# A change to a kernel

A Trainium2 kernel in raw Bass. Each change is traced through the code before it is run; then its result is given, and at the end why.

## The inputs

From the reference program:

~~~python
kernel_name = 'mk_decoder_postln_d2_seqx_r4_b11fa6'
~~~

The reference program's inputs, by name, type and shape:

~~~text
x: float32 [8, 512, 256]
ctx_1024: float32 [8, 512, 256]
mask_BxSxS2_bk1: bool [8, 512, 512]
L0_attn_norm_weight: float32 [256]
L0_attn_router_w: float32 [8, 256]
L0_attn_router_b: float32 [8]
L0_attn_w_hg: float32 [8, 512, 256]
L0_attn_w_out: float32 [8, 256, 256]
L0_xattn_Wq: float32 [256, 256]
L0_xattn_bq: float32 [256]
L0_xattn_Wk: float32 [256, 256]
L0_xattn_bk: float32 [256]
L0_xattn_Wv: float32 [256, 256]
L0_xattn_bv: float32 [256]
L0_xattn_Wo: float32 [256, 256]
L0_xattn_bo: float32 [256]
L0_ffn_Wr: float32 [256, 8]
L0_ffn_norm_w: float32 [8, 256]
L0_ffn_Wg: float32 [8, 256, 512]
L0_ffn_Wu: float32 [8, 256, 512]
L0_ffn_Wd: float32 [8, 512, 256]
L0_ffn_f_norm: float32 [256]
L0_ffn_fWg: float32 [256, 128]
L0_ffn_fWu: float32 [256, 128]
L0_ffn_fWd: float32 [128, 256]
L1_attn_Wq: float32 [256, 64]
L1_attn_Wk: float32 [256, 64]
L1_attn_Wv: float32 [256, 64]
L1_attn_Wo: float32 [64, 256]
L1_attn_bo: float32 [256]
L1_attn_Wg: float32 [256, 1]
L1_attn_bg: float32 [1]
L1_attn_decay_param: float32 [1]
L1_xattn_Wq: float32 [256, 256]
L1_xattn_bq: float32 [256]
L1_xattn_Wk: float32 [256, 256]
L1_xattn_bk: float32 [256]
L1_xattn_Wv: float32 [256, 256]
L1_xattn_bv: float32 [256]
L1_xattn_Wo: float32 [256, 256]
L1_xattn_bo: float32 [256]
L1_ffn_gate_w: float32 [256, 8]
L1_ffn_gate_b: float32 [8]
L1_ffn_expert_w: float32 [8, 256, 256]
L1_ffn_expert_b: float32 [8, 256]
~~~

## The kernel

This version passes the check below. Parts that the changes do not touch are left out, as marked.

~~~python
import math
from contextlib import ExitStack
import concourse.bass as bass
from concourse import mybir
F32 = mybir.dt.float32
BF16 = mybir.dt.bfloat16
U8 = mybir.dt.uint8
U32 = mybir.dt.uint32
ALU = mybir.AluOpType
ACT = mybir.ActivationFunctionType
AX = mybir.AxisListType
P = 128
B = 8
S = 512
D = 256
T = S // P
# ... lines 17 to 180 left out
def stage_rec(nc, a, x_all, inv_all, w_all):
    with ExitStack() as ctx:
# ... lines 183 to 332 left out
        def _(pe):
            pe.wait_ge(const_up, 3)
            def turn(b, u):
                pe.wait_ge(xn_up, b + 1)
                wait(pe, xnT_up, b)
                for k in range(DH):
                    for t in range(T):
                        ins = pe.transpose(ps_t[:, k, t * P:(t + 1) * P], xn[u][:, t, k * P:(k + 1) * P], ident[:, :])
                ins.then_inc(t_up, 1)
            turn(0, 0)
            def body(b, u, i):
# ... lines 344 to 354 left out
                if inside(b, 0, B - 2):
                    turn(b + 1, 1 - u)
# ... lines 357 to 486 left out
                    for m in range(DH):
                        for h in range(DH):
                            ins = pe.matmul(ps_qk[n][:, m, :], w[:, h, m * P:(m + 1) * P], src[:, h, :], start=(h == 0), stop=(h == DH - 1))
                    ins.then_inc(mm_up, 1)
                wait(pe, v_up, b)
                for t in range(T):
                    for h in range(DH):
                        ins = pe.matmul(ps_v[:, t, :], cT[u][:, h, t * P:(t + 1) * P], wv[:, h, :], start=(h == 0), stop=(h == DH - 1))
                ins.then_inc(mm_up, 1)
            pairs(pe, body)
CAP = 1024
F = 512
FF = 128
def col(ap):
    return ap.rearrange("p (n o) -> p n o", o=1)
def row(ap):
    return ap.rearrange("p (o n) -> p o n", o=1)
M = 64
MASKED = -1.0e9
class Later:
    def __init__(self, nc, ctx, room):
        sb = self.carve(room)
        self.ident, self.mhalf = sb([P, P]), sb([P, T])
        self.x3 = [sb([P, T, D]) for _ in range(2)]
        self.m_wq, self.m_wk, self.m_wv = sb([P, DH, P]), sb([P, DH, P]), sb([P, DH, M + 2])
        self.m_wo, self.m_bo = sb([P, D]), sb([P, D])
        self.bg, self.dp = sb([P, 1]), sb([P, 1])
        self.age_i = ctx.enter_context(nc.sbuf_tensor("age_i", [P, 1], mybir.dt.int32))
        self.age, self.fade = sb([P, 1]), sb([P, S])
        self.gv, self.masked = sb([P, T, P]), sb([P, S])
        self.wq, self.wk, self.wv, self.woT = (sb([P, DH, D]) for _ in range(4))
        self.wqk, self.wvo = sb([P, DH, D]), sb([P, DH, D])
        self.bq, self.bk, self.bv = (sb([P, DH]) for _ in range(3))
        self.bqw, self.bvw = sb([P, DH, P]), sb([P, DH, P])
        self.g_bias, self.cq_w, self.cq_b = sb([P, DH]), sb([P, DH, 2]), sb([P, 1])
        self.v_bias, self.bo = sb([P, D]), sb([P, D])
        self.ew, self.eb = sb([P, DH, E, D]), sb([E, D])
        self.gw, self.gb = sb([P, DH, E]), sb([P, E])
    def carve(self, room):
        at = [0]
        def sb(shape):
            n = math.prod(shape[1:])
            piece = room[0:shape[0], at[0]:at[0] + n]
            at[0] += n
            if len(shape) == 3:
                return piece.rearrange("p (a b) -> p a b", b=shape[2])
            if len(shape) == 4:
                return piece.rearrange("p (a b c) -> p a b c", b=shape[2], c=shape[3])
            return piece
        return sb
    def experts(self, room):
        sb = self.carve(room)
        self.wg, self.wu = ([sb([P, DH, F]) for _ in range(2)] for _ in range(2))
        self.wd, self.nw = [sb([P, F // P, D]) for _ in range(2)], [sb([P, DH]) for _ in range(2)]
    def load_expert(self, sp, a, m, done):
        e, w = m % E, m % 2
        sp.dma_start(self.wg[w][:, :, :], a["L0_ffn_Wg"][e].rearrange("(h p) f -> p h f", p=P)).then_inc(done, 16)
        sp.dma_start(self.wu[w][:, :, :], a["L0_ffn_Wu"][e].rearrange("(h p) f -> p h f", p=P)).then_inc(done, 16)
        sp.dma_start(self.wd[w][:, :, :], a["L0_ffn_Wd"][e].rearrange("(h p) n -> p h n", p=P)).then_inc(done, 16)
        sp.dma_start(self.nw[w][:, :], a["L0_ffn_norm_wP"][e]).then_inc(done, 16)
def stage_attend_route(nc, a, route_w, route_i, route_s, early, late, k):
    HU = H0 // 2
    N = B * H0
    NK = 6 * DK
    QP, KP = (0, 0, 1, 1, 0, 2), (0, 1, 0, 1, 2, 0)
    CH = 4
    NP = 4
    DROP = S - int(S * 0.9)
    ROUNDS = -(-DROP // 8)
    PICK = 2 * ROUNDS + 1
# ... lines 557 to 563 stand in the diff
        probs = [r.sb(f"probs{u}", [P, T, S]) for u in range(NP)]
        q = [r.sb(f"q{u}", [NK, CH, S], BF16) for u in range(2)]
        k_ = [r.sb(f"k{u}", [NK, CH, S], BF16) for u in range(2)]
        v = r.sb("v", [P, T, HU * DK])
        vm = r.sb("vm", [P, T, 2, QH, 2 * DK])
        oT = r.sb("oT", [P, 2, S])
        wo = r.sb("wo", [P, 2, D])
        bo = r.sb("bo", [P, D])
        x_in = [r.sb(f"x_in{u}", [P, T, D]) for u in range(2)]
        ident = r.sb("ident", [P, P])
        colsum = [r.sb(f"colsum{u}", [P, T, HU]) for u in range(2)]
        left = r.sb("left", [HU, S])
        m8 = r.sb("m8", [HU, 8])
        kept = r.sb("kept", [HU, S])
        small = r.sb("small", [P, 22, T])
        nmax, rsum, rinv, rms = ([small[:, 2 * i + u, :] for u in range(2)] for i in range(4))
        st6, mv = r.sb("st6", [P, T, 6]), r.sb("mv", [P, T, 2])
        ve, vr, scale, rstd, mhalf = (small[:, 8 + i, :] for i in range(5))
        xsT = r.sb("xsT", [P, DH, 2, P])
        wr = r.sb("wr", [P, DH, E])
        before, ones = r.sb("before", [P, P], BF16), r.sb("ones", [P, P], BF16)
        base_i, base, carry = r.sb("base_i", [P, E], mybir.dt.int32), r.sb("base", [P, E]), r.sb("carry", [P, E])
        sel = r.sb("sel", [P, T + 1, E], BF16)
        lg, ex, pos, place, ap_, far, half, one, two = (r.sb(n, [P, T, E]) for n in
            ("lg", "ex", "pos", "place", "ap", "far", "half", "one", "two"))
        pr, rep = r.sb("pr", [P, T, 2 * E]), r.sb("rep", [P, T, 2 * E])
        t8 = r.sb("t8", [P, T, 8])
        mx, sm, rs, top, tot, wab, wcd, ovf, nov = (small[:, 13 + i, :] for i in range(9))
        pf = r.sb("pf", [P, 2, T])
        pi = [r.sb(f"pi{u}", [P, 2, T], U32) for u in range(2)]
        fT = [probs[j // 2][:, 2 * (j % 2):2 * (j % 2) + 2, :] for j in range(4)]
        act_f = [probs[2][:, u, :] for u in range(2)]
        fw = probs[2][:, 2, :].rearrange("p (i h f) -> p i h f", h=DH, f=FF)
        fwd = probs[2][:, 3, 0:D]
        turned = [early[:, (16 + i) * 2 * DH * P:(17 + i) * 2 * DH * P].rearrange("p (h t q) -> p h t q", h=DH, q=P) for i in range(3)]
        fo = [probs[3][:, 2 * u:2 * u + 2, :].rearrange("p j (t d) -> p (j t) d", d=D) for u in range(2)]
        ps_s = [r.ps(f"ps_s{j}", [P, 2, S]) for j in range(2)]
        ps_t = [r.ps(f"ps_t{j}", [P, S]) for j in range(2)]
        ps_v = r.ps("ps_v", [P, S])
        ps_m = r.ps("ps_m", [P, S])
        ps_x = ps_m[:, :].rearrange("p (h t q) -> p h t q", h=DH, q=P)
        ps_x7 = ps_v[:, :].rearrange("p (h t q) -> p h t q", h=DH, q=P)
        ps_l = ps_m[:, 0:2 * E].rearrange("p (t e) -> p t e", e=E)
        ps_p = ps_m[:, 0:(T + 1) * E].rearrange("p (t e) -> p t e", e=E)
        c_ld, const_up, pad_up = r.sem("c_ld"), r.sem("const_up"), r.sem("pad_up")
        past_dve, past_pool, past_pe = (r.sem(n) for n in ("past_dve", "past_pool", "past_pe"))
        qk_ld, v_ld = [r.sem(f"qk_ld{u}") for u in range(2)], r.sem("v_ld")
        x_ld, x2_st = [r.sem(f"x_ld{u}") for u in range(2)], [r.sem(f"x2_st{u}") for u in range(2)]
        s_up, max_up, exp_up, rinv_up, norm_up, t_up = (r.sem(n) for n in
            ("s_up", "max_up", "exp_up", "rinv_up", "norm_up", "t_up"))
        copied = [r.sem(f"copied{t}") for t in range(T)]
        sums_up, left_up, kept_up, vm_up, first_up, vals_up, oT_up, y_up, add_up = (r.sem(n) for n in
            ("sums_up", "left_up", "kept_up", "vm_up", "first_up", "vals_up", "oT_up", "y_up", "add_up"))
        pick, found, xb_up, ln, scale_up, root_up, rms_up, fin_up = (r.sem(n) for n in
            ("pick", "found", "xb_up", "ln", "scale_up", "root_up", "rms_up", "fin_up"))
        xt_up, xsT_up, xT_st, lg_up, lg_v, soft_v, soft_s, link_v, sel_up, pos_up, pos_v, ind_up = (r.sem(n) for n in
            ("xt_up", "xsT_up", "xT_st", "lg_up", "lg_v", "soft_v", "soft_s", "link_v", "sel_up", "pos_up", "pos_v", "ind_up"))
        sent = [r.sem(f"sent{u}") for u in range(2)]
        fn_ld, fn_up, fn_st, f_ld, fT_ld = r.sem("fn_ld"), r.sem("fn_up"), r.sem("fn_st"), r.sem("f_ld"), [r.sem(f"fT_ld{j}") for j in range(4)]
        gu_up, gelu_up, hid_up, f_up, fo_up = (r.sem(n) for n in ("gu_up", "gelu_up", "hid_up", "f_up", "fo_up"))
        fo_st = [r.sem(f"fo_st{u}") for u in range(2)]
        k_ld, k_pad = r.sem("k_ld"), r.sem("k_pad")
        block = ctx.enter_context(nc.Block())
# ... lines 627 to 633 stand in the diff
            if hp % QH == 0:
                wait(eng, first_up if hp < QH else vals_up, g - 1)
            eng.wait_ge(t_up, 4 * m + t + 1)
            dst, src, out = probT[g % 2][:, hp, t, :], ps_t[t % 2][:, :], colsum[g % 2][:, t, hp:hp + 1]
            if eng is nc.vector:
                eng.tensor_scalar(dst, src, 1.0, 0.0, ALU.mult, ALU.add, accum_out=out).then_inc(copied[t], 1)
            else:
                eng.activation(dst, src, ACT.Copy, accum_out=out).then_inc(copied[t], 1)
        def half_chunk(eng, c, n):
            dst = (q, k_)[n][c % 2]
            for g in range(6):
                src = a["qk_parts"][c // 4, n, (QP, KP)[n][g], CH * DK * (c % 4):CH * DK * (c % 4 + 1), :]
                eng.dma_start(dst[g * DK:(g + 1) * DK, :, :], src.rearrange("(h d) s -> d h s", d=DK)).then_inc(qk_ld[c % 2], 16)
        @block.sync
        def _(sp):
            def chunk(c):
                wait(sp, s_up, 2 * CH * (c - 1))
                half_chunk(sp, c, 0)
                half_chunk(sp, c, 1)
            def value(g):
                wait(sp, vm_up, g)
                sp.dma_start(v[:, :, :], tok(a["v"][g // 2])[:, :, g % 2 * P:(g % 2 + 1) * P]).then_inc(v_ld, 16)
            def rows(b):
                if b >= 2:
                    sp.wait_ge(sent[b % 2], 16 * 2 * T * (b // 2))
                    sp.wait_ge(x2_st[b % 2], 16 * (b // 2))
                sp.dma_start(x_in[b % 2][:, :, :], tok(a["x1"][b])).then_inc(x_ld[b % 2], 16)
            def store_rows(b):
                sp.wait_ge(fin_up, b + 1)
                sp.dma_start(tok(a["x2"][b]), x_in[b % 2][:, :, :]).then_inc(x2_st[b % 2], 16)
            def store_turned(b, i, src):
                sp.wait_ge(xsT_up, 2 * b + i + 1)
                sp.dma_start(a["xT"][b, :, :, 2 * i * P:2 * (i + 1) * P], src[:, :, :, :].rearrange("p h t q -> p h (t q)")).then_inc(xT_st, 16)
            def load_turned(c):
                sp.wait_ge(xT_st, 32 * c + 32)
                wait(sp, gu_up, c - 3)
                sp.dma_start(fT[c % 4], a["xT"][c]).then_inc(fT_ld[c % 4], 16)
            def store_fallback(c):
                sp.wait_ge(fo_up, c + 1)
                sp.dma_start(tok(a["fallback"][c]), fo[c % 2]).then_inc(fo_st[c % 2], 16)
            half_chunk(sp, 0, 0)
            chunk(1)
            for i, n in enumerate(("fWg", "fWu")):
                sp.dma_start(xsT[:, i, :, :], a[f"L0_ffn_{n}"].rearrange("(h p) f -> p h f", p=P)).then_inc(fn_ld, 16)
            with nc.allow_non_contiguous_dma(reason="256 weights"):
                sp.dma_start(pf[:, 0, 0:DH], a["L0_ffn_f_norm"].rearrange("(h p) -> p h", p=P)).then_inc(fn_ld, 16)
            sp.dma_start(bo[:, :], row_bc(a["L0_xattn_bo"], P)).then_inc(c_ld, 16)
            sp.dma_start(wo[:, :, :], a["L0_xattn_WoP"].rearrange("u p n -> p u n")).then_inc(c_ld, 16)
            sp.dma_start(wr[:, :, :], a["L0_ffn_Wr"].rearrange("(h p) e -> p h e", p=P)).then_inc(c_ld, 16)
            for b in range(B):
                if b >= 1:
                    chunk(4 * b + 1)
                    value(2 * b - 1)
                if b >= 2:
                    store_rows(b - 2)
                chunk(4 * b + 2)
                if b == 0:
                    sp.wait_ge(fn_up, 2 * DH)
                    sp.dma_start(a["fw"], xsT[:, :, :, :].rearrange("p i h f -> p (i h f)")).then_inc(fn_st, 16)
                if b >= 2:
                    store_turned(b - 2, 0, xsT)
                    store_turned(b - 2, 1, xsT)
                chunk(4 * b + 3)
                value(2 * b)
                if b >= 1:
                    rows(b - 1)
                if b < B - 1:
                    chunk(4 * b + 4)
            value(2 * B - 1)
            sp.wait_ge(t_up, 4 * N)
# ... lines 704 to 745 left out
            for c in range(4, B):
                store_fallback(c)
            sp.wait_ge(k_ld, 16 * 35)
            for u in range(2):
                sp.wait_ge(x2_st[u], 16 * B // 2)
                sp.wait_ge(fo_st[u], 16 * B // 2)
                sp.wait_ge(sent[u], 16 * 2 * T * B // 2)
        @block.gpsimd
        def _(pool):
            pool.memset(vm[:, :, :, :, :], 0.0).then_inc(pad_up, 1)
            pool.memset(sel[:, T, :], 0.0).then_inc(pad_up, 1)
            pool.memset(pr[:, :, :], -1.0).then_inc(pad_up, 1)
            pool.memset(carry[:, :], 0.0).then_inc(pad_up, 1)
            pool.memset(mhalf[:, :], -0.5).then_inc(const_up, 1)
            pool.memset(ident[:, :], 0.0).then_inc(const_up, 1)
            pool.memset(probs[3][:, 0, 0:P], 1.0).then_inc(const_up, 1)
            pool.memset(ones[:, :], 1.0).then_inc(const_up, 1)
            pool.iota(base_i[:, :], pattern=[[S, E]], base=1, channel_multiplier=0).then_inc(const_up, 1)
            pool.wait_ge(const_up, 5)
            pool.affine_select(out=ident[:, :], in_=ident[:, :], compare_op=ALU.not_equal, fill=1.0, base=0,
                               pattern=[[-1, P]], channel_multiplier=1).then_inc(const_up, 1)
            pool.affine_select(out=probs[3][:, 0, 0:P], in_=probs[3][:, 0, 0:P], compare_op=ALU.is_gt, fill=0.0, base=0,
                               pattern=[[1, P]], channel_multiplier=-1).then_inc(const_up, 1)
            pool.tensor_copy(base[:, :], base_i[:, :]).then_inc(const_up, 1)
            pool.wait_ge(const_up, 8)
            pool.tensor_copy(before[:, :], probs[3][:, 0, 0:P]).then_inc(const_up, 1)
            def scatter(b, i):
                n, t = i // T, i % T
                if i == 0:
                    pool.wait_ge(ind_up, b + 1)
                    pool.wait_ge(fin_up, b + 1)
                    apart(pool, past_pool)
                pool.indirect_dma_start(out=a["buf"], out_offset=bass.IndirectOffsetOnAxis(ap=pi[b % 2][:, n, t:t + 1], axis=0),
                                        in_=x_in[b % 2][:, t, :], in_offset=None, bounds_check=E * CAP - 1,
                                        oob_is_err=False).then_inc(sent[b % 2], 16)
            def root(b):
                pool.wait_ge(ln, 3 * b + 3)
                pool.tensor_tensor(scale[:, :], ve[:, :], mhalf[:, :], ALU.pow).then_inc(scale_up, 1)
            def mean_square(b):
                pool.tensor_tensor(rstd[:, :], vr[:, :], mhalf[:, :], ALU.pow).then_inc(root_up, 1)
                pool.wait_ge(scale_up, b + 1)
                pool.tensor_tensor(rms[b % 2][:, :], ve[:, :], scale[:, :], ALU.mult).then_inc(root_up, 1)
                pool.wait_ge(root_up, 2 * b + 2)
                pool.tensor_tensor(rms[b % 2][:, :], rms[b % 2][:, :], rstd[:, :], ALU.mult).then_inc(rms_up, 1)
            def normalize(n):
                pool.wait_ge(rinv_up, n + 1)
                apart(pool, past_pool)
                for t in range(T):
                    ins = pool.tensor_scalar(probs[n % NP][:, t, :], probs[n % NP][:, t, :], rinv[n % 2][:, t:t + 1], 1.0,
                                             ALU.mult, ALU.mult)
                ins.then_inc(norm_up, 1)
            def add_bias(b):
                if b == 0:
                    pool.wait_ge(c_ld, 48)
                pool.wait_ge(x_ld[b % 2], 16 * (b // 2 + 1))
                x = x_in[b % 2]
                pool.tensor_tensor(x[:, :, :], x[:, :, :], row(bo[:, :]).to_broadcast([P, T, D]), ALU.add).then_inc(xb_up, 1)
            for n in range(LAST):
                b, u, h, g = place_of(n)
                if b >= 2 and (u, h) == (0, 1):
                    root(b - 2)
                if n < N:
                    normalize(n)
                if n == 5:
                    pool.wait_ge(fn_ld, 48)
                    for i in range(2):
                        for h_ in range(DH):
                            pool.tensor_scalar(xsT[:, i, h_, :], xsT[:, i, h_, :], pf[:, 0, h_:h_ + 1], 1.0, ALU.mult, ALU.mult).then_inc(fn_up, 1)
                if b >= 2 and (u, h) == (0, 1):
                    mean_square(b - 2)
                if b >= 1 and (u, h) == (1, 5):
                    add_bias(b - 1)
                c, i = (n - 2) // H0 - 3, (n - 2) % H0
                if c >= 0 and i < 2 * T:
                    scatter(c, i)
            for i in range(2 * T):
                scatter(B - 3, i)
            add_bias(B - 1)
            pool.wait_ge(vals_up, 2 * B)
            for w in (k.m_wq[:, :, :], k.m_wk[:, :, :], k.m_wv[:, :, :], k.m_wo[:, :]):
                pool.memset(w, 0.0).then_inc(k_pad, 1)
            pool.memset(k.gv[:, :, :], 0.0)
            for i in range(2):
                scatter(B - 2, i)
            root(B - 1)
            mean_square(B - 1)
            for i in range(2, 2 * T):
                scatter(B - 2, i)
            pool.memset(k.masked[:, :], MASKED)
            pool.memset(k.mhalf[:, :], -0.5)
            pool.tensor_copy(k.ident[:, :], ident[:, :])
            pool.iota(k.age_i[:, :], pattern=[[1, 1]], base=0, channel_multiplier=-1).then_inc(k_pad, 1)
            pool.wait_ge(k_pad, 5)
            pool.tensor_copy(k.age[:, :], k.age_i[:, :])
            for i in range(2 * T):
                scatter(B - 1, i)
            pool.wait_ge(k_ld, 16 * 35)
            pool.tensor_copy(k.bqw[:, :, :], col(k.bq[:, :]).to_broadcast([P, DH, P]))
            pool.tensor_copy(k.bvw[:, :, :], col(k.bv[:, :]).to_broadcast([P, DH, P]))
        @block.scalar
        def _(act):
            def exponentials(n, j):
                if n >= N:
                    return
                if j == 0:
                    wait(act, t_up, 4 * (n - NP + 1))
                act.wait_ge(max_up, 2 * n + j + 1)
                if n == NP - 1 and j == 0:
                    act.wait_ge(const_up, 9)
                for t in (2 * j, 2 * j + 1):
                    ins = act.activation(probs[n % NP][:, t, :], ps_s[j][:, t % 2, :], ACT.Exp,
                                         bias=nmax[n % 2][:, t:t + 1], accum_out=rsum[n % 2][:, t:t + 1])
                ins.then_inc(exp_up, 1)
            def turned_rows(b, i, dst, src):
                act.wait_ge(xt_up, 2 * b + i + 1)
                if dst is xsT:
                    wait(act, xT_st, 32 * b + 16 * i)
                    act.wait_ge(fn_st, 16)
                else:
                    act.wait_ge(vals_up, 2 * B - 1)
                act.activation(dst[:, :, :, :], src[:, :, :, :], ACT.Copy).then_inc(xsT_up, 1)
            def softmax(b):
                act.wait_ge(soft_v, b + 1)
                act.activation(ex[:, :, :], lg[:, :, :], ACT.Exp).then_inc(soft_s, 1)
            def turned_output(g):
                act.wait_ge(vals_up, g + 1)
                wait(act, y_up, 2 * (g // 2))
                act.activation(oT[:, g % 2, :], ps_v[:, :], ACT.Copy).then_inc(oT_up, 1)
            def gated(c):
                act.wait_ge(gu_up, c + 1)
                wait(act, f_up, c - 1)
                act.activation(act_f[c % 2], ps_s[c % 2][:, 0, :], ACT.Gelu).then_inc(gelu_up, 1)
            def fallback(c):
                act.wait_ge(f_up, c + 1)
                wait(act, fo_st[c % 2], 16 * (c // 2))
                for j in range(2):
                    ins = act.activation(fo[c % 2][:, 2 * j:2 * j + 2, :], ps_t[j][:, :].rearrange("p (t d) -> p t d", d=D), ACT.Copy)
                ins.then_inc(fo_up, 1)
            half_chunk(act, 0, 1)
            for n in range(LAST):
                b, u, h, g = place_of(n)
                copy_tile(act, n, 0)
                if h == 6 and g >= 2:
                    turned_output(g - 2)
                exponentials(n, 0)
                copy_tile(act, n, 1)
                copy_tile(act, n, 2)
# ... lines 893 to 918 left out
        def _(dve):
# ... lines 920 to 926 left out
            def reciprocal(n):
                if not 0 <= n < N:
# ... lines 929 to 932 left out
            def maxima(n, j):
                if n >= N:
# ... lines 935 to 937 left out
            def search(g, h, places):
# ... lines 939 to 941 left out
                for step in (3 * (h - 3) + place_ for place_ in places):
                    n = (step - 1) // 2
                    if step == 0:
                        dve.wait_ge(sums_up, g + 1)
                        wait(dve, pick, start)
                        dve.tensor_scalar(left[:, ::-1], ps_m[0:HU, :], -1.0, None, ALU.mult).then_inc(left_up, 1)
# ... lines 948 to 965 left out
            def mask_values(g):
                dve.wait_ge(kept_up, g + 1)
                dve.wait_ge(v_ld, 16 * (g + 1))
                for q4 in range(2):
                    ins = dve.tensor_tensor(vm[:, :, q4, :, q4 * DK:(q4 + 1) * DK],
                                            v[:, :, q4 * QH * DK:(q4 + 1) * QH * DK].rearrange("p t (j d) -> p t j d", d=DK),
                                            ps_m[:, 0:T * HU].rearrange("p (t q j o) -> p t q j o", t=T, q=2, o=1)[:, :, q4, :, :]
# ... lines 973 to 995 left out
            def finish(b):
                dve.wait_ge(scale_up, b + 1)
                for t in range(T):
                    ins = dve.tensor_scalar(x_in[b % 2][:, t, :], x_in[b % 2][:, t, :], mv[:, t, 0:1], scale[:, t:t + 1],
                                            ALU.subtract, ALU.mult)
                ins.then_inc(fin_up, 1)
# ... lines 1002 to 1055 left out
                link(dve.tensor_tensor(pos[:, :, :], pos[:, :, :], row(base[:, :]).to_broadcast([P, T, E]), ALU.add))
                dve.wait_ge(sel_up, b + 1)
                join()
                link(dve.tensor_tensor(place[:, :, :], pos[:, :, :], sel[:, 0:T, :], ALU.mult))
                join()
                dve.tensor_reduce(top[:, :], place[:, :, :], AX.X, ALU.max)
                link(dve.tensor_reduce(tot[:, :], place[:, :, :], AX.X, ALU.add))
            def slots(b):
                join()
                dve.tensor_scalar(pf[:, 0, :], top[:, :], -1.0, None, ALU.add)
                link(dve.scalar_tensor_tensor(pf[:, 1, :], tot[:, :], -1.0, top[:, :], ALU.add, ALU.subtract))
                join()
                wait(dve, sent[b % 2], 16 * 2 * T * (b // 2))
                dve.tensor_copy(pi[b % 2][:, :, :], pf[:, :, :]).then_inc(ind_up, 1)
            def weights(b):
                dve.tensor_scalar(route_i[:, b, :, :], pf[:, :, :], float(E * CAP - 1), None, ALU.min)
                dve.tensor_scalar(route_w[:, b, 2, :], top[:, :], BIG, None, ALU.is_gt)
                dve.tensor_scalar(nov[:, :], top[:, :], BIG, None, ALU.is_le)
                dve.tensor_tensor(ap_[:, :, :], pr[:, :, 0:E], sel[:, 0:T, :], ALU.mult)
                dve.tensor_tensor(one[:, :, :], place[:, :, :], col(top[:, :]).to_broadcast([P, T, E]), ALU.is_equal)
                link(dve.tensor_tensor(two[:, :, :], place[:, :, :], col(top[:, :]).to_broadcast([P, T, E]), ALU.not_equal))
                join()
                dve.tensor_tensor(one[:, :, :], one[:, :, :], ap_[:, :, :], ALU.mult)
                link(dve.tensor_tensor(two[:, :, :], two[:, :, :], ap_[:, :, :], ALU.mult))
                join()
                dve.tensor_reduce(wab[:, :], one[:, :, :], AX.X, ALU.add)
                link(dve.tensor_reduce(wcd[:, :], two[:, :, :], AX.X, ALU.add))
                join()
                dve.tensor_tensor(route_w[:, b, 0, :], wab[:, :], nov[:, :], ALU.mult)
                link(dve.tensor_tensor(route_w[:, b, 1, :], wcd[:, :], nov[:, :], ALU.mult))
                join()
                link(dve.scalar_tensor_tensor(wab[:, :], route_w[:, b, 0, :], 2.0, route_w[:, b, 1, :], ALU.add, ALU.add))
                join()
                dve.tensor_tensor(route_s[:, b, :], wab[:, :], rms[b % 2][:, :], ALU.mult)
            def hidden(c):
                dve.wait_ge(gelu_up, c + 1)
                dve.tensor_tensor(act_f[c % 2], act_f[c % 2], ps_s[c % 2][:, 1, :], ALU.mult).then_inc(hid_up, 1)
            for n in range(LAST):
                b, u, h, g = place_of(n)
                maxima(n, 0)
                reciprocal(n - 1)
                copy_tile(dve, n, 0)
                if h == 0 and g >= 2:
                    mask_values(g - 2)
                search(g - 1, h, (0,))
                maxima(n, 1)
                copy_tile(dve, n, 1)
                copy_tile(dve, n, 2)
                search(g - 1, h, (1, 2, 3) if h == HU - 1 else (1, 2))
                copy_tile(dve, n, 3)
                if b >= 1 and u == 1 and h in (6, 7):
                    add(b - 1, h - 6, ps_m)
                if b >= 2 and (u, h) == (0, 0):
                    stats(b - 2)
                if b >= 3 and (u, h) == (0, 1):
                    places(b - 3)
                    slots(b - 3)
                if b >= 2 and (u, h) == (0, 2):
                    finish(b - 2)
                if b >= 2 and u == 0 and h in (5, 7):
                    logits(b - 2, h // 2 - 2)
                if b >= 2 and (u, h) == (0, 7):
                    shifted(b - 2)
                if b >= 3 and (u, h) == (1, 0):
                    weights(b - 3)
                if b >= 2 and (u, h) == (1, 1):
                    shares(b - 2)
                if b >= 2 and (u, h) == (1, 2):
                    best(b - 2)
                    chosen(b - 2)
                if b >= 2 and (u, h) == (1, 5):
                    positions(b - 2)
            finish(B - 2)
            search(2 * B - 1, 3, (0, 1, 2))
            weights(B - 3)
            search(2 * B - 1, 4, (0, 1, 2))
            logits(B - 2, 0)
            search(2 * B - 1, 5, (0, 1, 2))
            hidden(0)
            search(2 * B - 1, 6, (0, 1, 2))
            search(2 * B - 1, 7, (0, 1, 2, 3))
            logits(B - 2, 1)
            shifted(B - 2)
            mask_values(2 * B - 1)
            hidden(1)
            shares(B - 2)
            best(B - 2)
            chosen(B - 2)
            positions(B - 2)
            places(B - 2)
            slots(B - 2)
            add(B - 1, 0, ps_m)
            add(B - 1, 1, ps_v)
            stats(B - 1)
            weights(B - 2)
            finish(B - 1)
            hidden(2)
            logits_last(B - 1)
            shifted(B - 1)
            shares(B - 1)
            best(B - 1)
            chosen(B - 1)
            positions(B - 1)
            places(B - 1)
            slots(B - 1)
            hidden(3)
            weights(B - 1)
            for c in range(4, B):
                hidden(c)
        @block.tensor
        def _(pe):
            pe.wait_ge(const_up, 6)
            def values(g, four, t):
                if not 0 <= g < 2 * B:
                    return
                if (four, t) == (0, 0):
                    pe.wait_ge(vm_up, g + 1)
                    wait(pe, oT_up, g)
                for j in range(QH):
                    ins = pe.matmul(ps_v[32 * j:32 * j + 32, :], vm[:, t, four, j, :], probT[g % 2][:, QH * four + j, t, :],
                                    start=(four == 0 and t == 0), stop=(four == 1 and t == T - 1))
                if t == T - 1:
                    ins.then_inc((first_up, vals_up)[four], 1)
            def scores(n, j):
                if n >= N:
                    return
                c = n // CH
                if j == 0 and n % CH == 0:
                    pe.wait_ge(qk_ld[c % 2], 192 * (c // 2 + 1))
                wait(pe, exp_up, 2 * (n - 1) + j + 1)
                for t in (2 * j, 2 * j + 1):
                    ins = pe.matmul(ps_s[j][:, t % 2, :], q[c % 2][:, n % CH, t * P:(t + 1) * P], k_[c % 2][:, n % CH, :],
                                    start=True, stop=True)
                ins.then_inc(s_up, 1)
            def turn(m, t):
                if not 0 <= m < N:
                    return
                if t == 0:
                    pe.wait_ge(norm_up, m + 1)
                wait(pe, copied[(t + 2) % T], m + (t >= 2))
                for i in range(T):
                    ins = pe.transpose(ps_t[t % 2][:, i * P:(i + 1) * P], probs[m % NP][:, i, t * P:(t + 1) * P], ident[:, :])
                ins.then_inc(t_up, 1)
            def masks(g):
                b = (g + 2) // 2
# ... lines 1201 to 1208 left out
                for t in range(T):
                    ins = pe.transpose(ps_m[:, t * HU:(t + 1) * HU], kept[:, t * P:(t + 1) * P], ident[0:HU, 0:HU])
                ins.then_inc(kept_up, 1)
            def sums(g):
                for t in range(T):
                    pe.wait_ge(copied[t], HU * (g + 1))
                wait(pe, vm_up, g)
                for t in range(T):
                    ins = pe.transpose(ps_m[0:HU, t * P:(t + 1) * P], colsum[g % 2][:, t, :], ident[:, :])
                ins.then_inc(sums_up, 1)
            def output(b, i, dst):
                if (b, i) == (0, 0):
                    pe.wait_ge(c_ld, 48)
                pe.wait_ge(oT_up, 2 * b + 2)
                if dst is ps_m and i == 0:
                    pe.wait_ge(left_up, min(2 * b + 3, 2 * B))
                    if b >= 1:
                        pe.wait_ge(pos_v, b)
                elif dst is ps_m:
                    pe.wait_ge(add_up, 2 * b + 1)
                for t in (2 * i, 2 * i + 1):
                    for g in range(2):
                        ins = pe.matmul(dst[:, (t % 2) * D:(t % 2 + 1) * D], oT[:, g, t * P:(t + 1) * P], wo[:, g, :],
                                        start=(g == 0), stop=(g == 1))
                ins.then_inc(y_up, 1)
            def turn_rows(b, i, dst):
                pe.wait_ge(fin_up, b + 1)
                if dst is ps_x and i == 0:
                    pe.wait_ge(left_up, min(2 * b + 4, 2 * B))
                elif dst is ps_x:
                    pe.wait_ge(lg_v, 2 * b + 1)
                for t in range(2):
                    for h in range(DH):
                        ins = pe.transpose(dst[:, h, t, :], x_in[b % 2][:, 2 * i + t, h * P:(h + 1) * P], ident[:, :])
                ins.then_inc(xt_up, 1)
            def logits(b, i, src, dst):
                pe.wait_ge(xsT_up, 2 * b + (i + 1 if dst is ps_l else 2))
                for t in range(2):
                    for h in range(DH):
                        ins = pe.matmul(dst[:, t, :], src[:, h, t, :], wr[:, h, :], start=(h == 0), stop=(h == DH - 1))
                ins.then_inc(lg_up, 1)
            def positions(b):
                pe.wait_ge(sel_up, b + 1)
                if b < B - 2:
                    pe.wait_ge(left_up, 2 * b + 5)
                pe.wait_ge(vm_up, min(2 * b + 4, 2 * B))
                pe.wait_ge(const_up, 9)
                pe.matmul(ps_p[:, :, :], before[:, :], sel[:, :, :], start=True, stop=False)
                for s in range(T):
                    ins = pe.matmul(ps_p[:, s + 1:, :], ones[:, :], sel[:, 0:T - s, :], start=False, stop=(s == T - 1))
                ins.then_inc(pos_up, 1)
            def gates(c):
                if c == 0:
                    pe.wait_ge(f_ld, 32)
                    pe.wait_ge(exp_up, 2 * N)
                wait(pe, hid_up, c - 1)
                pe.wait_ge(fT_ld[c % 4], 16 * (c // 4 + 1))
                for i in range(2):
                    for h in range(DH):
                        ins = pe.matmul(ps_s[c % 2][:, i, :], fw[:, i, h, :], fT[c % 4][:, h, :], start=(h == 0), stop=(h == DH - 1))
                ins.then_inc(gu_up, 1)
            def down(c):
                pe.wait_ge(hid_up, c + 1)
                if c == 0:
                    for t in range(T):
                        pe.wait_ge(copied[t], N)
                wait(pe, fo_up, c)
                for t in range(T):
                    ins = pe.matmul(ps_t[t // 2][:, t % 2 * D:(t % 2 + 1) * D], act_f[c % 2][:, t * P:(t + 1) * P], fwd, start=True, stop=True)
                ins.then_inc(f_up, 1)
            scores(0, 0)
            for n in range(LAST):
# ... lines 1281 to 1294 stand in the diff
                if 2 <= h < 2 + T:
                    values(g - 2, 1, h - 2)
                if b >= 1 and u == 1 and h in (6, 7):
                    output(b - 1, h - 6, ps_m)
                if b >= 2 and u == 0 and h in (4, 6):
                    turn_rows(b - 2, h // 2 - 2, ps_x)
                if b >= 2 and u == 0 and h in (5, 7):
                    logits(b - 2, h // 2 - 2, xsT, ps_l)
                if b >= 2 and (u, h) == (1, 4):
                    positions(b - 2)
# ... lines 1305 to 1311 stand in the diff
                values(2 * B - 2, 1, t)
            turn_rows(B - 2, 0, ps_x)
            gates(0)
            logits(B - 2, 0, xsT, ps_l)
            gates(1)
            turn_rows(B - 2, 1, ps_x)
            down(0)
            logits(B - 2, 1, turned[0], ps_l)
            masks(2 * B - 1)
            for four in range(2):
                for t in range(T):
                    values(2 * B - 1, four, t)
            positions(B - 2)
            down(1)
            output(B - 1, 0, ps_m)
            output(B - 1, 1, ps_v)
            gates(2)
            turn_rows(B - 1, 0, ps_x)
            turn_rows(B - 1, 1, ps_x7)
            down(2)
            logits(B - 1, 0, turned[1], ps_p)
            logits(B - 1, 1, turned[2], ps_p[:, 2:, :])
            gates(3)
            positions(B - 1)
            down(3)
            for c in range(4, B):
                gates(c)
                down(c)
def stage_experts(nc, a, route_w, route_i, route_s, k):
    FT = F // P
    NU = 2 * E
    FADE = S.bit_length() - 1
    with ExitStack() as ctx:
        r = Room(nc, ctx, "ex")
        xs = [r.sb(f"xs{j}", [P, T, D]) for j in range(3)]
        xsT, out = ([r.sb(f"{n}{u}", s) for u in range(2)] for n, s in (("xsT", [P, DH, S]), ("out", [P, T, D])))
        hid = [r.sb(f"hid{u}", [P, FT, S]) for u in range(2)]
        wg, wu, wd, nw = k.wg, k.wu, k.wd, k.nw
        x2, fb, z = (r.sb(n, [P, T, D]) for n in ("x2", "fb", "z"))
        rows = r.sb("rows", [P, 2, T, D])
        st6, mv, ve, rstd = r.sb("st6", [P, T, 6]), r.sb("mv", [P, T, 2]), r.sb("ve", [P, T]), r.sb("rstd", [P, T])
        sg, decay = r.sb("sg", [P, 1]), r.sb("decay", [P, FADE + 1])
        ps_t = r.ps("ps_t", [P, DH, S])
        ps_g = [r.ps(f"ps_g{j}", [P, S]) for j in range(2)]
        ps_u = [r.ps(f"ps_u{j}", [P, S]) for j in range(2)]
        ps_d = r.ps("ps_d", [P, T, D])
        ld = [r.sem(f"ld{j}") for j in range(3)]
        st, w_ld = ([r.sem(f"{n}{u}") for u in range(2)] for n in ("st", "w_ld"))
        t_up, xsT_up, gu_up, gelu_up, hid_up, d_up, out_up = (r.sem(n) for n in
            ("t_up", "xsT_up", "gu_up", "gelu_up", "hid_up", "d_up", "out_up"))
        prod_up, kept_up, x2_ld, gat, m_f, m_var, m_root, m_x3, past_dve, past_pool = (r.sem(n) for n in
            ("prod_up", "kept_up", "x2_ld", "gat", "m_f", "m_var", "m_root", "m_x3", "past_dve", "past_pool"))
        sig_up, decay_up, fade_up, grown = (r.sem(n) for n in ("sig_up", "decay_up", "fade_up", "grown"))
        block = ctx.enter_context(nc.Block())
        @block.sync
        def _(sp):
            def load(m):
                sp.dma_start(xs[m % 3][:, :, :], tok(a["buf"][m * S:(m + 1) * S, :])).then_inc(ld[m % 3], 16)
            for m in range(3):
                load(m)
            sp.dma_start(x2[:, :, :], tok(a["x2"][0])).then_inc(x2_ld, 16)
            sp.dma_start(fb[:, :, :], tok(a["fallback"][0])).then_inc(x2_ld, 16)
            for m in range(NU):
                sp.wait_ge(out_up, m + 1)
                sp.dma_start(tok(a["results"][m * S:(m + 1) * S, :]), out[m % 2][:, :, :]).then_inc(st[m % 2], 16)
                if m + 3 < NU:
                    load(m + 3)
                if m + 2 < NU:
                    k.load_expert(sp, a, m + 2, w_ld[m % 2])
            for u in range(2):
                sp.wait_ge(st[u], 16 * NU // 2)
        @block.gpsimd
        def _(pool):
# ... lines 1385 to 1401 left out
        def _(act):
            def turn(m):
                u = m % 2
                wait(act, w_ld[u], 64 * (m // 2))
                act.wait_ge(t_up, m + 1)
                wait(act, gu_up, FT * (m - 1))
                for h in range(DH):
                    ins = act.activation(xsT[u][:, h, :], ps_t[:, h, :], ACT.Copy, scale=nw[u][:, h:h + 1])
                ins.then_inc(xsT_up, 1)
# ... lines 1411 to 1420 left out
            turn(0)
            for m in range(NU):
# ... lines 1423 to 1426 left out
                if m + 1 < NU:
                    turn(m + 1)
# ... lines 1429 to 1486 left out
        def _(pe):
            def turn(m):
                pe.wait_ge(ld[m % 3], 16 * (m // 3 + 1))
                wait(pe, xsT_up, m)
                for h in range(DH):
                    for t in range(T):
                        ins = pe.transpose(ps_t[:, h, t * P:(t + 1) * P], xs[m % 3][:, t, h * P:(h + 1) * P], k.ident[:, :])
                ins.then_inc(t_up, 1)
# ... lines 1495 to 1507 left out
            turn(0)
            pe.wait_ge(kept_up, 1)
            for m in range(NU):
# ... lines 1511 to 1519 left out
                if m + 1 < NU:
                    turn(m + 1)
# ... lines 1522 to 1542 left out
def stage_tail(nc, a, route_w, route_i, route_s, k):
# ... lines 1544 to 1546 left out
    with ExitStack() as ctx:
# ... lines 1548 to 2013 left out
        def _(pe):
            def turn(src):
                for h in range(DH):
                    for t in range(T):
                        ins = pe.transpose(ps_w[:, h, t * P:(t + 1) * P], src[:, t, h * P:(h + 1) * P], ident[:, :])
                return ins
            def m_turn(b):
# ... lines 2021 to 2023 left out
                turn(x3[b % 2]).then_inc(m_t, 1)
# ... lines 2025 to 2060 left out
            def x_turn(b):
# ... lines 2062 to 2064 left out
                turn(x4[b % 2]).then_inc(x_t, 1)
# ... lines 2066 to 2117 left out
            def g_turn(c):
# ... lines 2119 to 2121 left out
                turn(x5[c % 2]).then_inc(g_t, 1)
# ... lines 2123 to 2286 left out
~~~

## The check

Each version is built for the chip and then run in the instruction-level simulator with its race detector on. The run must end, and the outputs must be finite and agree with the reference within bounds. A version can fail by a data race, a semaphore race, a deadlock, NaN or inf, wrong values, a read of memory that it has not written, or a refusal by the build. The simulator fills memory that was never written with NaN and refuses most reads of bytes that still belong to an earlier tile.

## Change 1, to the kernel above

~~~diff
--- before.py
+++ after.py
@@ -557,7 +557,8 @@
     GONE = -3.0e38
     BIG = 16384.0
     BY_VECTOR = ((0, 1), (1, 1), (2, 0), (3, 0), (5, 1))
-    LAST = N + 2
+    LAG = 3
+    LAST = N + LAG
     with ExitStack() as ctx:
         r = Room(nc, ctx, "xa")
         probT = [room[:, :].rearrange("p (j t s) -> p j t s", t=T, s=S) for room in (early, late)]
@@ -627,7 +628,7 @@
         def place_of(n):
             return n // H0, n // HU % 2, n % HU, n // HU
         def copy_tile(eng, n, t):
-            h, m = n % HU, n - 2
+            h, m = n % HU, n - LAG
             if not 0 <= m < N or ((h, t) in BY_VECTOR) != (eng is nc.vector):
                 return
             g, hp = m // HU, m % HU
@@ -1281,14 +1282,14 @@
                 b, u, h, g = place_of(n)
                 if h == 2:
                     values(g - 2, 0, 3)
-                turn(n - 2, 0)
+                turn(n - LAG, 0)
                 if h == 0 and g >= 2:
                     masks(g - 2)
                 if h == 3 and g >= 1:
                     sums(g - 1)
                 scores(n, 1)
-                turn(n - 2, 1)
-                turn(n - 2, 2)
+                turn(n - LAG, 1)
+                turn(n - LAG, 2)
                 if h == 1:
                     values(g - 2, 0, 1)
                     values(g - 2, 0, 2)
@@ -1305,7 +1306,7 @@
                 scores(n + 1, 0)
                 if h == 0:
                     values(g - 2, 0, 0)
-                turn(n - 2, 3)
+                turn(n - LAG, 3)
             sums(2 * B - 1)
             values(2 * B - 2, 0, 3)
             for t in range(T):
~~~

### Trace

1. The hunks in order, with no judgement.
   - Hunk 1: `LAST = N + 2` becomes `LAG = 3`, `LAST = N + LAG`. Every engine loop `for n in range(LAST)` gains one trip.
   - Hunk 2: `copy_tile` takes `m = n - LAG`. It touches `probT`, `ps_t`, `colsum`, `copied`.
   - Hunk 3: PE `turn(n - 2, 0..2)` becomes `turn(n - LAG, ...)`. It touches `probs[m % NP]`, `ps_t`, `t_up`, `norm_up`.
   - Hunk 4: the same for `turn(n - LAG, 3)`. The lines after the loop stay.

2. Constants. `HU * DK` fills `P` in `value(g)`, and `h == HU - 1` sits beside uses of h = 6 and 7. With `place_of(n)` = `n // H0, n // HU % 2, n % HU, n // HU`, the schedule fits H0 = 16, HU = 8. N = 8 × 16 = 128. The old loop ended at n = 129; the new one ends at n = 130.

3. Does a ring of four `probs` slots still suffice? `exponentials(n, 0)` executes `wait(act, t_up, 4 * (n - NP + 1))`, which is 4(n − 3).
   - At n = 4 it needs t_up ≥ 4, so turn(0, 0..3) is finished. PE issues those in trip 3.
   - At n = 60 it needs 228, the end of turn(56, 3), issued in trip 59.
   - At n = 127 it needs 496, turn(123, 3), issued in trip 126.
   The slot is free and no cycle forms, because PE trip n − 1 needs nothing from exp(n) before its last turn except scores, which wait on exp of earlier heads.

4. Is `ps_t` still guarded? `wait(pe, copied[(t + 2) % T], m + (t >= 2))` counts in m, not n. turn(m, 0) needs copied[2] ≥ m, and turn(m, 2) needs copied[0] ≥ m + 1. Both hold for any lag. `copied[0]` and `copied[1]` get their increments from two engines, but turn(m + 1, t) is behind copied[t] ≥ m + 1, so they stay ordered.

5. Do the group-level consumers still come after the copies? `sums(g - 1)` at h = 3 waits `copied[t] >= HU * g`. The last head of group g − 1 is m = 8g − 1, now turned at n = 8g + 2, h = 2, one trip before. For g = 1 the copy of m = 7 falls at n = 10, and sums(0) comes at n = 11. This closes. For `probT` reuse, copies of group g start at n = 8g + 3 behind `first_up` ≥ g − 1, and values(g − 2, 0, 3) is issued at h = 2. This also closes.

6. Now the new trip, n = 130: b = 8, u = 0, h = 2, g = 16. What else in the loops answers to that place? On DVE: `if b >= 2 and (u, h) == (0, 2): finish(b - 2)`. That is finish(6). Directly after the loop stands `finish(B - 2)`, again finish(6). The old loop stopped at h = 1, so the line after it was the only call. Now the tile is finished twice.

7. What follows from the second finish(6)? It executes `dve.tensor_scalar(x_in[b % 2][:, t, :], x_in[b % 2][:, t, :], mv..., scale..., ALU.subtract, ALU.mult)` in place on `x_in[0]`.
   - The first call ends with `.then_inc(fin_up, 1)`, taking fin_up to 7.
   - The only wait in the second call is `scale_up >= 7`, already met by root(6) in Pool trip 129. Nothing between the calls waits on the first call's completion. The Trainium skill's Vector engine page says a same-engine read after write is not made safe by the DRAIN.
   - PE's `turn_rows(B - 2, 0, ps_x)` waits `fin_up >= b + 1` = 7 and then transposes from `x_in[0]`. The first call already supplies 7, so this read is not ordered with the second call's writes. Its other wait, left_up ≥ 16, can delay it but does not name the second finish.
   - `store_rows(6)` has the same wait, fin_up ≥ 7, before its DMA reads `x_in[0]`; its call lies in the left-out SP lines.
   So the DVE pair has an unordered read after write, and the consumers of fin_up = 7 can meet the rewrite.

8. Pool at n = 130: `c, i = (n - 2) // H0 - 3, (n - 2) % H0` gives 128 // 16 − 3 = 5 and i = 0, so scatter(5, 0) is issued. At n = 129 it was c = 4, i = 15, which is not below 2T = 8. After the loop `for i in range(2 * T): scatter(B - 3, i)` issues scatter(5, 0) once more.
   - Two indirect DMAs write the same rows of `buf` without a wait on `sent` between them; the DMA page of the Trainium skill says the queue does not order them.
   - `sent[1]` gains 16 too many. `slots(7)` waits 16 × 8 × 3 = 384, the exact total of batches 1, 3 and 5, and can now pass with one scatter still in flight before it rewrites `pi[1]`.

9. PE at n = 130: `if h == 2: values(g - 2, 0, 3)` is values(14, 0, 3), and `2 <= h < 2 + T` adds values(14, 1, 0). After the loop come values(14, 0, 3) and values(14, 1, t) for t = 0..3 again. Those matmuls have start False, so the products of (0, 3) and (1, 0) are added twice into `ps_v`. That is a finite error in group 14, hence in batch 7. `first_up` goes one higher, but its largest waited value is 14, so nothing hangs.

10. Does anything hang before these? scatter(5, 0) waits ind_up ≥ 6, from slots(5) in DVE trip 129, and fin_up ≥ 6. finish(6) waits scale_up ≥ 7, from Pool trip 129. All are met by earlier trips, and the extra counts only make `wait_ge` easier. ACT's trip 130 adds only the copies of m = 127 among its printed lines.

11. Weighing. The lag itself is sound in the steady state; the added trip collides with the tail written out after the loops. Wrong values from the doubled accumulation and doubled normalisation would show only when outputs are compared. The unordered accesses come earlier, while the run is still under way: the back-to-back in-place finish(6) on `x_in[0]`, its readers released at fin_up = 7, and the repeated scatter. The shifted `sent[1]` count is met later. The forecast is a data race first, with wrong values as the next candidate.

Verdict before the run: it fails with a data race (chance of passing: 2 in 100).

### Result

The version failed with a data race.

~~~text
RaceCondition: Single-core race (core 0)
WRITE(scratch_buf) without proper synchronization with prior op WRITE(scratch_buf) that updates xa_sent1 to 272, but this WRITE only waited on xa_sent1 >= 256. Both are SDMA packets (numbered per (queue, engine) ring, over the whole run, in the order their producers registered them): prior is packet #40 on SWDGE queue 0 (qPoolDynamic) engine 0; current is packet #41 on SWDGE queue 0 (qPoolDynamic) engine 0: same ring (engine 0), but no packet from #40 up to (not including) #41 carries DMB or WB, and a bit on the later packet itself orders nothing before it. Remedy: DMB or WB on the earlier pac [cut]
Prior Instruction I-3422 :  PL DMACopy out=[dt.float32@scratch_buf_set:[[256, 8192], [1, 256]]] in=[dt.float32@xa_x_in1_set:[[1024, 128], [1, 256]], dt.uint32@xa_pi1_set:[[8, 128], [1, 1]], R[Pool_val_8191_3420]] queue=qPoolDynamic mode=Copy oob_is_err=False cce_op=AluOpType.bypass single_packet=False ant_dge_precooked=False  update:S[xa_sent1]+=16
Current Instruction I-3428 :  PL DMACopy out=[dt.float32@scratch_buf_set:[[256, 8192], [1, 256]]] in=[dt.float32@xa_x_in1_set:[[1024, 128], [1, 256]], dt.uint32@xa_pi1_set:[[8, 128], [1, 1]], R[Pool_val_8191_3426]] queue=qPoolDynamic mode=Copy oob_is_err=False cce_op=AluOpType.bypass single_packet=False ant_dge_precooked=False  update:S[xa_sent1]+=16
~~~

## Trying a fix

Step 8 found it: `xa_sent1` at 256 covers batches 1 and 3, and 272 is trip 130's scatter(5, 0), which the tail repeats into `scratch_buf`. Steps 6 and 9 name the same slip in `finish(6)` and `values(14, ...)`. Each tail must start after the work of trip 130.

~~~diff
--- before.py
+++ after.py
@@ -820,5 +820,5 @@
                 if c >= 0 and i < 2 * T:
                     scatter(c, i)
-            for i in range(2 * T):
+            for i in range(1, 2 * T):
                 scatter(B - 3, i)
             add_bias(B - 1)
@@ -1127,5 +1127,4 @@
                 if b >= 2 and (u, h) == (1, 5):
                     positions(b - 2)
-            finish(B - 2)
             search(2 * B - 1, 3, (0, 1, 2))
             weights(B - 3)
@@ -1309,6 +1308,5 @@
                 turn(n - LAG, 3)
             sums(2 * B - 1)
-            values(2 * B - 2, 0, 3)
-            for t in range(T):
+            for t in range(1, T):
                 values(2 * B - 2, 1, t)
             turn_rows(B - 2, 0, ps_x)
~~~

Every scatter, finish and value product is issued once again, so `sent`, `fin_up` and `first_up` return to their old totals. The lag of three stays, and trip 130 still turns and copies head 127 before `sums(15)`. The matmuls moved into that trip read group 14, whose copies ended at trip 122. The remaining risk is a left-out ACT or DVE line that answers to place (0, 2), or a hidden order over `probs`; both look unlikely. Chance of passing: 88 in 100.

The patched version passed the check.

The run confirms that the three hunks together pass; none was tested alone, and the patched version was not run on a chip. The patch cures the fault: the repeated scatter is gone, as are the second `finish(6)` and the repeated products. It adds no wait and gives up nothing of the lag of three. The forecast's doubt about left-out lines at place (0, 2) was a guess, and nothing came of it. The printed lines show no further place to mend.

## Why change 1 failed

The rule is the message's: a ring by itself does not order packets write against write unless the earlier one, or one between them, carries DMB or WB, and here no wait for the earlier one's full semaphore count (`xa_sent1` >= 272) stands between the two; the DMA page agrees that a queue does not order writes. The scatters of one batch are likewise unordered in the kernel before the change; likely their distinct target rows protect them. A repeated scatter loses that protection.

The reported pair likely writes identical bytes. A chip is harmed all the same: by the code, the extra trip normalises batch 6 twice and adds two products twice into `ps_v` (not run).

The trace in hindsight. The forecast was right. Step 8 decided it, and its counts recompute (c = 5, i = 0; 384 for `slots(7)`).

Step 7's "So the DVE pair has an unordered read after write" stands, since no wait lies between the two calls; on a chip the read is likely not stale, for between the two operations on one slice of `x_in[0]` stand three other Vector operations, and the Vector page lists one intervening operation as removing the stale read. Its claim about the readers released at fin_up = 7 stands for `store_rows(6)`, not run. For `turn_rows(B - 2, 0, ps_x)` it is too strong: the sixteenth `left_up` comes from `search(2 * B - 1, 3, (0, 1, 2))`, which stands behind the second `finish(6)` in the in-order Vector queue, so that wait likely does order the read after the rewrite. Step 11 repeats this overstatement when it counts the readers of the back-to-back `finish(6)`, `turn_rows(B - 2, 0, ps_x)` with them, among the unordered accesses.

Step 9's doubled sums stand, not run. Step 2 inferred H0 and HU; the counts of the message follow from T and the batch numbers and do not test them, but `search(2 * B - 1, 7, (0, 1, 2, 3))` beside `h == HU - 1` fits HU = 8. `apart` and the SP tail are left out.

To carry over. When a software-pipelined loop gains a trip, evaluate every engine's conditions at that trip and compare them with the work written out after the loop. A guard that used to stop just short may now repeat a scatter, an in-place update or an accumulation.
